# A change to a kernel

A Trainium2 kernel in Tile for eight cores. Each change is traced through the code before it is run; then its result is given, and at the end why.

## The reference

~~~python
import numpy as np
import jax
import jax.numpy as jnp
def _softmax(x, axis=-1):
    return jax.nn.softmax(x, axis=axis)
def _gelu(x):
    return jax.nn.gelu(x, approximate=True)
def _silu(x):
    return jax.nn.silu(x)
def _sigmoid(x):
    return jax.nn.sigmoid(x)
def _layernorm(x, axis=-1, eps=1e-5):
    m = jnp.mean(x, axis=axis, keepdims=True)
    v = jnp.var(x, axis=axis, keepdims=True)
    return (x - m) / jnp.sqrt(v + eps)
def _scatter_add(tgt, idx, src, axis=0):
    return tgt.at[idx].add(src)
def _segment_sum(src, seg, n):
    return jax.ops.segment_sum(src, seg, n)
kernel_name = 'mk_conv_preact_d1_conv_nhwc128_6d1b78'
def setup_float32(seed: int = 0):
    np.random.seed(seed)
    _w = jnp.asarray
    def _rec_inputs():
        import jax
        import jax.numpy as jnp
        _gk = jax.random.key(0)
        x = -0.000125 + 0.9999 * jax.random.normal(jax.random.fold_in(_gk, 1), (16, 64, 256, 128), jnp.float32)
        return x
    x = _rec_inputs()
    def _L0_conv_setup():
        import jax, jax.numpy as jnp
        import numpy as np
        NUM_HEAD = 2
        key = jax.random.key(0)
        k1, k2, k3 = jax.random.split(key, 3)
        B, G, L, C = (16, 64, 256, 128)
        x = jax.random.normal(k1, (B, G, L, C), dtype=jnp.float32)
        W_qkv = jax.random.normal(k2, (3 * C, C), dtype=jnp.float32) * C ** (-0.5)
        b_qkv = jax.random.normal(k3, (3 * C,), dtype=jnp.float32) * 0.02
        return {'x': x, 'W_qkv': W_qkv, 'b_qkv': b_qkv}
    _L0_conv_all = _L0_conv_setup()
    _L0_conv_in = {k: v for k, v in _L0_conv_all.items() if k in ('W_qkv', 'b_qkv', )}
    del _L0_conv_all
    return {
        "x": x,
        "L0_conv_W_qkv": _L0_conv_in["W_qkv"],
        "L0_conv_b_qkv": _L0_conv_in["b_qkv"],
    }
def reference_float32(x, L0_conv_W_qkv, L0_conv_b_qkv):
    import jax
    import jax.numpy as jnp
    def _L0_conv_ref(x, W_qkv, b_qkv):
        import jax, jax.numpy as jnp
        import numpy as np
        NUM_HEAD = 2
        B, G, L, C = x.shape
        H = NUM_HEAD
        c = C // H
        scale = C ** 0.5
        qkv = jnp.einsum('bglc,dc->bgld', x, W_qkv) + b_qkv
        qkv = qkv.reshape(B, G, L, 3, H, c).transpose(3, 0, 1, 4, 2, 5)
        q, k, v = (qkv[0], qkv[1], qkv[2])
        score = jnp.einsum('bghlc,bghmc->bghlm', q, k) / scale
        score = jax.nn.softmax(score, axis=-1)
        out = jnp.einsum('bghlm,bghmc->bghlc', score, v)
        out = out.transpose(0, 1, 3, 2, 4).reshape(B, G, L, C)
        return out
    def _gn(v, G=32, eps=1e-5):
        B_, H_, W_, C_ = v.shape
        g = v.reshape(B_, H_, W_, G, C_ // G)
        m = jnp.mean(g, axis=(1, 2, 4), keepdims=True)
        s = jnp.var(g, axis=(1, 2, 4), keepdims=True)
        return ((g - m) / jnp.sqrt(s + eps)).reshape(v.shape)
    def _ln_c(v, eps=1e-6):
        m = jnp.mean(v, axis=-1, keepdims=True)
        s = jnp.var(v, axis=-1, keepdims=True)
        return (v - m) / jnp.sqrt(s + eps)
    def _ln_t(v, eps=1e-5):
        m = jnp.mean(v, axis=-1, keepdims=True)
        s = jnp.var(v, axis=-1, keepdims=True)
        return (v - m) / jnp.sqrt(s + eps)
    def _to_tokens(v):
        B_, H_, W_, C_ = v.shape
        return v.reshape(B_, H_ * W_, C_)
    def _from_tokens(t, like):
        return t.reshape(like.shape)
    x = x + _L0_conv_ref(_gn(x), L0_conv_W_qkv, L0_conv_b_qkv)
    return x
_drawn_inputs = setup_float32
def setup_float32(seed=0):
    import zlib
    import numpy as np
    out = dict(_drawn_inputs(seed))
    spreads = {}
    factors = {}
    for name, (base, spread) in spreads.items():
        noise = np.random.default_rng([zlib.crc32(name.encode()), seed]).standard_normal(out[name].shape)
        drawn = base * np.exp(spread * noise) if base else spread * noise
        out[name] = jnp.asarray(drawn.astype(out[name].dtype))
    for name, factor in factors.items():
        out[name] = (out[name] * factor).astype(out[name].dtype)
    return out
def setup_inputs():
    return {k: jnp.asarray(v).astype(jnp.bfloat16) for k, v in setup_float32(0).items()}
def reference(**inputs):
    out = reference_float32(**{k: v.astype(jnp.float32) for k, v in inputs.items()})
    return jax.tree.map(lambda v: v.astype(jnp.bfloat16), out)
~~~

## The kernel

This version passes the check below.

~~~python
import concourse.bass as bass
import concourse.tile as tile
from concourse import mybir
from concourse.libnrt import PhysicalAddress, get_dma_mask_from_physical, logical_to_physical_core_id
from concourse.masks import make_identity
F32 = mybir.dt.float32
BF = mybir.dt.bfloat16
ALU = mybir.AluOpType
ACTF = mybir.ActivationFunctionType
AX = mybir.AxisListType
NC = 8
G8 = [list(range(NC))]
NBATCH = 16
GPC = 8
S = 3
V_BUFS = 3
N_UNITS = NBATCH * GPC // 2
rounds = [(0, 1), (1, 2), (2, 4)] + [(4 * b, 4 * b + 4) for b in range(1, NBATCH - 1)] + [(60, 62), (62, 63), (63, 64)]
round_of = {u: r for r, (lo, hi) in enumerate(rounds) for u in range(lo, hi)}
STAT_GROUPS = [[0], [1, 2], [3]] + [[b, b + 1] for b in range(4, NBATCH, 2)]
def input_shard_spec():
    return {}
def kernel(tc, ins, outs):
    nc = tc.nc
    x, W, bqkv = ins["x"], ins["L0_conv_W_qkv"], ins["L0_conv_b_qkv"]
    out = outs[0]
    B, G, L, C = x.shape
    scale = float(C) ** -0.5
    xv = x.rearrange("b g (p j) c -> b p g (j c)", j=2)
    ov = out.rearrange("b g (p j) c -> b p g (j c)", j=2)
    import contextlib
    with contextlib.ExitStack() as st:
        const = st.enter_context(tc.sbuf_pool(name="const", bufs=1))
        work = st.enter_context(tc.sbuf_pool(name="work", bufs=3))
        spool = st.enter_context(tc.sbuf_pool(name="spool", bufs=1))
        small = st.enter_context(tc.sbuf_pool(name="small", bufs=2))
        ps_s = st.enter_context(tc.psum_pool(name="ps_s", bufs=2))
        ps_o = st.enter_context(tc.psum_pool(name="ps_o", bufs=1))
        ps_a = st.enter_context(tc.psum_pool(name="ps_a", bufs=2))
        w_sb = const.tile([128, 3, 128], BF, name="w_sb")
        nc.scalar.dma_start(out=w_sb[:], in_=W.rearrange("(t d) c -> d t c", t=3))
        b_sb = const.tile([3, 128], BF, name="b_sb")
        nc.scalar.dma_start(out=b_sb[:], in_=bqkv.rearrange("(t d) -> t d", t=3))
        bv_row = const.tile([1, 128], BF, name="bv_row")
        nc.scalar.dma_start(out=bv_row[:], in_=bqkv[256:384].rearrange("(o d) -> o d", o=1))
        pid = nc.sync.snap(nc.sync.partition_id())
        g0 = nc.sync.snap(pid * GPC)
        xs = [const.tile([128, GPC, 256], BF, name=f"x{b}") for b in range(NBATCH)]
        for h in range(4):
            nc.sync.dma_start(out=xs[0][:, 2 * h:2 * h + 2, :], in_=xv[0][:, bass.ds(g0 + 2 * h, 2), :])
        is0 = nc.sync.snap(pid == 0)
        def load(b):
            nc.sync.dma_start(out=xs[b][:], in_=xv[b][:, bass.ds(g0, GPC), :])
        load(1)
        load(2)
        def gated_load(b):
            nc.vector.memset(xs[b][0:1, 0, 0:2], 0.0)
            load(b)
        warm = const.tile([128, 512], BF, name="warm")
        nc.vector.memset(warm[:], 0.0)
        ident = const.tile([128, 128], BF, name="ident")
        make_identity(nc, ident[:])
        identf = const.tile([128, 128], F32, name="identf")
        nc.vector.tensor_copy(identf[:], ident[:])
        blk = const.tile([128, 128], F32, name="blk")
        nc.vector.reduce_sum(
            blk[:, 0:32], ident[:].rearrange("p (g e) -> p g e", e=4), axis=AX.X)
        blk2 = const.tile([128, 32, 4], F32, name="blk2")
        nc.vector.tensor_copy(blk2[:], blk[:, 0:32].unsqueeze(2).to_broadcast([128, 32, 4]))
        n_el = float(4 * G * L)
        sel = const.tile([2 * NC, 2], F32, name="sel")
        nc.vector.reduce_sum(sel[:], identf[0:2 * NC, 0:2 * NC].rearrange("p (r t) -> p t r", t=2), axis=AX.X)
        nc.vector.tensor_scalar(sel[:], sel[:], 1.0 / n_el, None, op0=ALU.mult)
        ones_c = const.tile([128, 1], BF, name="ones_c")
        nc.vector.memset(ones_c[:], 1.0)
        ones_r = const.tile([1, 128], BF, name="ones_r")
        nc.vector.memset(ones_r[:], 1.0)
        mhalf = const.tile([128, 16], F32, name="mhalf")
        nc.gpsimd.memset(mhalf[:], -0.5)
        vbufs = []
        for i in range(V_BUFS):
            v = const.tile([128, 4, 2, 65], BF, name=f"v{i}")
            nc.gpsimd.memset(v[:, :, :, 64:65], 1.0)
            vbufs.append(v)
        wT = const.tile([128, 3, 128], BF, name="wT")
        bT = const.tile([128, 3], F32, name="bT")
        bv = const.tile([128, 128], F32, name="bv")
        def prepare_weights():
            pw = ps_a.tile([128, 1024], BF, name="pa", tag="pa")
            for t in range(3):
                nc.tensor.transpose(pw[:, t * 128:(t + 1) * 128], w_sb[:, t, :], ident[:])
            nc.vector.tensor_copy(wT[:].rearrange("p t d -> p (t d)"), pw[:, 0:384])
            pb = ps_a.tile([128, 1024], BF, name="pa", tag="pa")
            nc.tensor.transpose(pb[:, 0:3], b_sb[:], ident[0:3, 0:3])
            nc.vector.tensor_copy(bT[:], pb[:, 0:3])
            pbv = ps_a.tile([128, 512], F32, name="pa", tag="pa")
            nc.tensor.matmul(pbv[:, 0:128], lhsT=ones_r[:], rhs=bv_row[:], start=True, stop=True)
            nc.vector.tensor_copy(bv[:], pbv[:, 0:128])
        mv = const.tile([128, NBATCH, 2], F32, name="mv")
        acc = ps_o.tile([128, 2, 512], F32, name="acc")
        xt = acc[:].rearrange("p n f -> p (n f)").bitcast(BF).rearrange("p (n f) -> p n f", n=2)[:, :, 768:1024]
        SG = {}
        def gram_pe(gi, i):
            b = STAT_GROUPS[gi][i]
            pg = ps_a.tile([128, 512], F32, name="pa", tag="pa")
            n = GPC * 2
            for k in range(n):
                ch = xs[b][:, k // 2, (k % 2) * 128:(k % 2) * 128 + 128]
                nc.tensor.matmul(pg[:, 0:128], lhsT=ch, rhs=ch, start=(k == 0), stop=(k == n - 1), skip_group_check=True)
                nc.tensor.matmul(pg[:, 128:129], lhsT=ch, rhs=ones_c[:], start=False, stop=(k == n - 1), skip_group_check=True)
            SG["pg", b] = pg
        def gram_dve(gi, i):
            b = STAT_GROUPS[gi][i]
            pg = SG.pop(("pg", b))
            sm = small.tile([128, 2], F32, name="sm")
            dg = small.tile([128, 128], F32, name="dg")
            nc.vector.tensor_tensor(dg[:], pg[:, 0:128], identf[:], op=ALU.mult)
            nc.vector.tensor_copy(sm[:, 0:1], pg[:, 128:129])
            nc.vector.reduce_sum(sm[:, 1:2], dg[:], axis=AX.X)
            SG["sm", b] = sm
        def group_pe(gi, i):
            b = STAT_GROUPS[gi][i]
            pst = ps_a.tile([128, 512], F32, name="pa", tag="pa")
            nc.tensor.matmul(pst[0:2, 0:128], lhsT=SG.pop(("sm", b))[:], rhs=blk2[:].rearrange("p g e -> p (g e)"), start=True, stop=True)
            SG["pst", b] = pst
        def group_dve(gi, i):
            bs = STAT_GROUPS[gi]
            nb, b = len(bs), bs[i]
            if i == 0:
                SG["mine", gi] = spool.tile([2, nb, 128], F32, name=f"mine{gi}", tag=f"mine{nb}")
                SG["every", gi] = spool.tile([2 * NC, nb, 128], F32, name=f"every{gi}", tag=f"every{nb}")
            nc.vector.tensor_copy(SG["mine", gi][:, i, :], SG.pop(("pst", b))[0:2, 0:128])
        def send_stats(gi):
            mine, every = SG["mine", gi], SG["every", gi]
            with tc.collective(replica_groups=G8, shared_outs=[every[:]], sems=1, stream="stat") as cc:
                inc = cc.remote_dma_broadcast_einops(
                    every[:].rearrange("p n f -> p (n f)"), mine[:].rearrange("p n f -> p (n f)"),
                    remote_sem=cc.sems[0], repeat="R p f -> S (R p) f")
                cc.wait_inc(cc.sems[0], inc, acquire=[every[:]])
        def stats_pe(gi):
            every, bs = SG["every", gi], STAT_GROUPS[gi]
            pe = ps_a.tile([128, 512], F32, name="pa", tag="pa")
            for i in range(len(bs)):
                nc.tensor.matmul(pe[:, 2 * i:2 * i + 2], lhsT=every[:, i, :], rhs=sel[:], start=True, stop=True)
            SG["pe", gi] = pe
        def stats_fin(gi):
            bs = STAT_GROUPS[gi]
            nb = len(bs)
            m = small.tile([128, nb, 2], F32, name="m", tag=f"m{nb}")
            nc.vector.tensor_copy(m[:].rearrange("p n t -> p (n t)"), SG.pop(("pe", gi))[:, 0:2 * nb])
            eng = nc.gpsimd
            var = small.tile([128, nb], F32, name="var", tag=f"var{nb}")
            eng.tensor_tensor(var[:], m[:, :, 0], m[:, :, 0], op=ALU.mult)
            eng.tensor_tensor(var[:], m[:, :, 1], var[:], op=ALU.subtract)
            eng.tensor_scalar(var[:], var[:], 0.0, 1e-5, op0=ALU.max, op1=ALU.add)
            eng.tensor_tensor(mv[:, bs[0]:bs[0] + nb, 1], var[:], mhalf[:, 0:nb], op=ALU.pow)
            eng.tensor_copy(mv[:, bs[0]:bs[0] + nb, 0], m[:, :, 0])
        def gram(gi, i):
            for f in (gram_pe, gram_dve, group_pe, group_dve):
                f(gi, i)
        def finish_stats(gi):
            stats_pe(gi)
            stats_fin(gi)
        rz_all = const.tile([128, N_UNITS, 8], F32, name="rz_all")
        T = {}
        def tr(u):
            if u >= N_UNITS:
                return
            b, p = u // 4, u % 4
            for i in range(4):
                nc.tensor.transpose(xt[:, i // 2, (i % 2) * 128:(i % 2) * 128 + 128], xs[b][:, 2 * p + i // 2, (i % 2) * 128:(i % 2) * 128 + 128], ident[:])
        def norm(u):
            if u >= N_UNITS:
                return
            b = u // 4
            xn = work.tile([128, 512], BF, name="xn")
            nc.vector.tensor_scalar(xn[:].rearrange("p (n f) -> p n f", n=2), xt, mv[:, b, 0:1], mv[:, b, 1:2], op0=ALU.subtract, op1=ALU.mult)
            T["xn", u] = xn
        def k_pe(u):
            if u >= N_UNITS:
                return
            pk = ps_a.tile([128, 512], F32, name="pa", tag="pa")
            nc.tensor.matmul(pk[:], lhsT=wT[:, 1, :], rhs=T["xn", u][:], start=True, stop=True)
            T["pk", u] = pk
        def q_pe(u):
            if u >= N_UNITS:
                return
            pq = ps_a.tile([128, 512], F32, name="pa", tag="pa")
            nc.tensor.matmul(pq[:], lhsT=wT[:, 0, :], rhs=T["xn", u][:], start=True, stop=True)
            T["pq", u] = pq
        def k_act(u):
            if u >= N_UNITS:
                return
            k = work.tile([128, 512], BF, name="k")
            nc.scalar.activation(k[:], T.pop(("pk", u))[:], ACTF.Identity, bias=bT[:, 1:2])
            T["k", u] = k
        def q_dve(u):
            if u >= N_UNITS:
                return
            q = work.tile([128, 512], BF, name="q")
            nc.vector.tensor_scalar(q[:], T.pop(("pq", u))[:], bT[:, 0:1], None, op0=ALU.add)
            T["q", u] = q
        def v_pe(u):
            if u >= N_UNITS:
                return
            xn = T.pop(("xn", u))
            pv = ps_a.tile([128, 512], F32, name="pa", tag="pa")
            for i in range(4):
                nc.tensor.matmul(pv[:, i * 128:(i + 1) * 128], lhsT=xn[:, i * 128:(i + 1) * 128], rhs=wT[:, 2, :], start=True, stop=True)
            T["pv", u] = pv
        def v_dve(u):
            if u >= N_UNITS:
                return
            v = vbufs[u % V_BUFS]
            nc.vector.tensor_tensor(
                v[:, :, :, 0:64], T.pop(("pv", u))[:].rearrange("p (i h c) -> p i h c", i=4, h=2),
                bv[:].rearrange("p (o h c) -> p o h c", o=1, h=2).to_broadcast([128, 4, 2, 64]), op=ALU.add)
        def score(u, n):
            if u >= N_UNITS:
                return
            q, k = T["q", u], T["k", u]
            s = ps_s.tile([128, 2, 2, 256], F32, name="s")
            for m in range(2):
                for h in range(2):
                    nc.tensor.matmul(
                        s[:, h, m, :], lhsT=k[h * 64:h * 64 + 64, n * 256 + m * 128:n * 256 + m * 128 + 128],
                        rhs=q[h * 64:h * 64 + 64, n * 256:n * 256 + 256], start=True, stop=True)
            T["s", u, n] = s
        def expo(u, n):
            if u >= N_UNITS:
                return
            p = work.tile([128, 2, 2, 256], BF, name="p", bufs=4)
            nc.scalar.activation(p[:], T.pop(("s", u, n))[:], ACTF.Exp, scale=scale)
            T["p", u, n] = p
        def attend(u, n):
            if not 0 <= u < N_UNITS:
                return
            p, v = T.pop(("p", u, n)), vbufs[u % V_BUFS]
            for j in range(2):
                for h in range(2):
                    g = j * 2 + h
                    for m in range(2):
                        nc.tensor.matmul(
                            acc[:, n, g * 65:g * 65 + 65], lhsT=p[:, h, m, j * 128:j * 128 + 128],
                            rhs=v[:, n * 2 + m, h, :], start=(m == 0), stop=(m == 1))
        ov4 = acc[:, :, 0:260].rearrange("p n (g e) -> p n g e", e=65)
        def rz_of(u):
            return rz_all[:, u, :].rearrange("p (n g o) -> p n g o", n=2, o=1)
        def recip(u):
            if 0 <= u < N_UNITS:
                nc.vector.reciprocal(rz_of(u), ov4[:, :, :, 64:65])
        def divide(u):
            if 0 <= u < N_UNITS:
                t = work.tile([128, 2, 4, 64], F32, name="t", bufs=4)
                nc.vector.tensor_tensor(t[:], ov4[:, :, :, 0:64], rz_of(u).to_broadcast([128, 2, 4, 64]), op=ALU.mult)
                T["t", u] = t
        def residual(u):
            if not 0 <= u < N_UNITS:
                return
            b, pr = u // 4, u % 4
            r = round_of[u]
            lo = rounds[r][0]
            if u == lo:
                T["ot", r] = work.tile([128, GPC * 256], BF, name="ot")
            o_t = T["ot", r]
            nc.gpsimd.tensor_tensor(
                o_t[:, (u - lo) * 512:(u - lo + 1) * 512], T.pop(("t", u))[:].rearrange("p n g c -> p (n g c)"),
                xs[b][:, 2 * pr:2 * pr + 2, :].rearrange("p n f -> p (n f)"), op=ALU.add)
            if u == rounds[r][1] - 1:
                send_round(r, T.pop(("ot", r)))
        recv = [[const.tile([128, GPC * 256], BF, name=f"recv{s}_{k}") for k in range(NC - 1)] for s in range(S)]
        piggy = {}
        def send_round(r, o_t):
            lo, hi = rounds[r]
            gi = piggy.get(r)
            stat = [SG["every", gi][:]] if gi is not None else []
            b, p0, w = lo // 4, lo % 4, (hi - lo) * 512
            rs = recv[r % S]
            with tc.collective(replica_groups=G8, shared_outs=[t[:] for t in rs] + stat, sems=1 + len(stat), alternate_barrier_sems=True) as cc:
                if stat:
                    mine, every = SG["mine", gi], SG["every", gi]
                    inc = cc.remote_dma_broadcast_einops(
                        every[:].rearrange("p n f -> p (n f)"), mine[:].rearrange("p n f -> p (n f)"),
                        remote_sem=cc.sems[1], repeat="R p f -> S (R p) f")
                    cc.wait_inc(cc.sems[1], inc, acquire=stat)
                for arm in tc.SwitchCoreId([mybir.EngineType.Pool], n=128):
                    rank = arm.logical % NC
                    if rank == 0:
                        cc.wait_entry_barrier(synchronizes=[t[:] for t in rs])
                        n = 0
                        for lg in range(1, NC):
                            src = logical_to_physical_core_id(arm.logical + lg, 0, trn_type="TRN2")
                            n += bin(get_dma_mask_from_physical(src, arm.pa.phys)).count("1")
                        cc.wait_inc(cc.sems[0], n, acquire=[t[:] for t in rs])
                    else:
                        root = logical_to_physical_core_id(arm.logical - rank, 0, trn_type="TRN2")
                        mask = get_dma_mask_from_physical(arm.pa.phys, root)
                        cc.remote_dma(rs[rank - 1][:, 0:w], o_t[:, 0:w], remote_sem=cc.sems[0],
                                      pid=PhysicalAddress.from_phys(root).pnc, routing_id=arm.pa.rid, dma_engine_mask=mask)
            ng = 2 * (hi - lo)
            step = min(ng, 4)
            for k in range(NC):
                src = (o_t if k == 0 else rs[k - 1])[:, 0:w].rearrange("p (n f) -> p n f", f=256)
                gs = k * GPC + 2 * p0
                for i in range(0, ng, step):
                    nc.sync.dma_start(out=ov[b][:, gs + i:gs + i + step, :], in_=src[:, i:i + step, :], cond=is0)
        ET = mybir.EngineType
        pe_todo, dve_todo, end_todo = {}, {}, {}
        def plan(gi, grams, r, fin):
            for i, at in enumerate(grams):
                pe_todo.setdefault(at, []).append(lambda i=i: gram_pe(gi, i))
                dve_todo.setdefault(at, []).append(lambda i=i: gram_dve(gi, i))
                pe_todo.setdefault(at + 1, []).insert(0, lambda i=i: group_pe(gi, i))
                dve_todo.setdefault(at + 1, []).insert(0, lambda i=i: group_dve(gi, i))
            piggy[r] = gi
            pe_todo.setdefault(fin, []).insert(0, lambda: stats_pe(gi))
            dve_todo.setdefault(fin, []).insert(0, lambda: stats_fin(gi))
        plan(2, [2], 2, 7)
        plan(3, [5, 6], 3, 12)
        plan(4, [9, 10], 4, 18)
        plan(5, [15, 17], 6, 26)
        plan(6, [22, 25], 8, 34)
        plan(7, [30, 33], 10, 42)
        plan(8, [38, 41], 12, 50)
        loads = {u: u + 5 for u in range(6, NBATCH - 5)}
        def warm_up(n):
            wp = ps_s.tile([128, 2, 2, 256], F32, name="s")
            for _ in range(n):
                nc.tensor.matmul(wp[:, 0, :, :].rearrange("p m l -> p (m l)"), lhsT=warm[:, 0:128], rhs=warm[:], start=True, stop=True)
        with tc.manual_schedule(engines={ET.PE, ET.Activation, ET.DVE, ET.Pool}):
            warm_up(10)
            gram_pe(0, 0)
            warm_up(2)
            gram_dve(0, 0)
            group_pe(0, 0)
            group_dve(0, 0)
            send_stats(0)
            for b in range(3, 7):
                gated_load(b)
            prepare_weights()
            tr(0)
            gram_pe(1, 0)
            gram_dve(1, 0)
            warm_up(2)
            group_pe(1, 0)
            gram_pe(1, 1)
            group_dve(1, 0)
            gram_dve(1, 1)
            warm_up(2)
            group_pe(1, 1)
            group_dve(1, 1)
            warm_up(2)
            finish_stats(0)
            send_stats(1)
            warm_up(4)
            norm(0)
            for b in range(7, 11):
                gated_load(b)
            k_pe(0)
            q_pe(0)
            k_act(0)
            tr(1)
            q_dve(0)
            norm(1)
            score(0, 0)
            v_pe(0)
            tr(2)
            v_dve(0)
            k_pe(1)
            q_pe(1)
            k_act(1)
            norm(2)
            q_dve(1)
            tr(3)
            for u in range(N_UNITS + 1):
                if u == 1:
                    finish_stats(1)
                if u in loads:
                    gated_load(loads[u])
                attend(u - 1, 1)
                k_pe(u + 2)
                score(u, 1)
                q_pe(u + 2)
                expo(u, 0)
                recip(u - 1)
                norm(u + 3)
                divide(u - 1)
                residual(u - 1)
                k_act(u + 2)
                q_dve(u + 2)
                score(u + 1, 0)
                v_pe(u + 1)
                tr(u + 4)
                v_dve(u + 1)
                attend(u, 0)
                expo(u, 1)
                for todo in (pe_todo, dve_todo, end_todo):
                    for f in todo.get(u, ()):
                        f()
~~~

## The check

Each version is built for the chip and then run in the instruction-level simulator with its race detector on. The run must end, and the outputs must be finite and agree with the reference within bounds. A version can fail by a data race, a semaphore race, a deadlock, NaN or inf, wrong values, a read of memory that it has not written, or a refusal by the build. The simulator fills memory that was never written with NaN and refuses most reads of bytes that still belong to an earlier tile. Tile gives a tile its slot at its first write; tiles of one tag take their slots in the order in which the code first writes them, while other ready work may be reordered; a deadlock over slots is found when the kernel is built.

## Change 1, to the kernel above

~~~diff
--- before.py
+++ after.py
@@ -71,6 +71,8 @@
         sel = const.tile([2 * NC, 2], F32, name="sel")
         nc.vector.reduce_sum(sel[:], identf[0:2 * NC, 0:2 * NC].rearrange("p (r t) -> p t r", t=2), axis=AX.X)
         nc.vector.tensor_scalar(sel[:], sel[:], 1.0 / n_el, None, op0=ALU.mult)
+        diag = const.tile([128, 64], F32, name="diag")
+        nc.vector.tensor_tensor(diag[:], identf[:, 0:64], identf[:, 64:128], op=ALU.add)
         ones_c = const.tile([128, 1], BF, name="ones_c")
         nc.vector.memset(ones_c[:], 1.0)
         ones_r = const.tile([1, 128], BF, name="ones_r")
@@ -100,32 +102,33 @@
         acc = ps_o.tile([128, 2, 512], F32, name="acc")
         xt = acc[:].rearrange("p n f -> p (n f)").bitcast(BF).rearrange("p (n f) -> p n f", n=2)[:, :, 768:1024]
         SG = {}
-        def gram_pe(gi, i):
-            b = STAT_GROUPS[gi][i]
-            pg = ps_a.tile([128, 512], F32, name="pa", tag="pa")
-            n = GPC * 2
+        group_of = {b: gi for gi, bs in enumerate(STAT_GROUPS) for b in bs}
+        def gram_pe(b, h):
+            n = GPC
             for k in range(n):
-                ch = xs[b][:, k // 2, (k % 2) * 128:(k % 2) * 128 + 128]
-                nc.tensor.matmul(pg[:, 0:128], lhsT=ch, rhs=ch, start=(k == 0), stop=(k == n - 1), skip_group_check=True)
-                nc.tensor.matmul(pg[:, 128:129], lhsT=ch, rhs=ones_c[:], start=False, stop=(k == n - 1), skip_group_check=True)
-            SG["pg", b] = pg
-        def gram_dve(gi, i):
-            b = STAT_GROUPS[gi][i]
-            pg = SG.pop(("pg", b))
-            sm = small.tile([128, 2], F32, name="sm")
-            dg = small.tile([128, 128], F32, name="dg")
-            nc.vector.tensor_tensor(dg[:], pg[:, 0:128], identf[:], op=ALU.mult)
-            nc.vector.tensor_copy(sm[:, 0:1], pg[:, 128:129])
+                kk = h * n + k
+                ch = xs[b][:, kk // 2, (kk % 2) * 128:(kk % 2) * 128 + 128]
+                for e in range(2):
+                    half = ch[:, e * 64:e * 64 + 64]
+                    nc.tensor.matmul(acc[e * 64:e * 64 + 64, h, 260:324], lhsT=half, rhs=half, start=(k == 0), stop=(k == n - 1), skip_group_check=True)
+                nc.tensor.matmul(acc[:, h, 324:325], lhsT=ch, rhs=ones_c[:], start=False, stop=(k == n - 1), skip_group_check=True)
+        def gram_dve(b, h):
+            sm = small.tile([128, 2], F32, name="sm", bufs=4)
+            dg = small.tile([128, 64], F32, name="dg")
+            nc.vector.tensor_tensor(dg[:], acc[:, h, 260:324], diag[:], op=ALU.mult)
+            nc.vector.tensor_copy(sm[:, 0:1], acc[:, h, 324:325])
             nc.vector.reduce_sum(sm[:, 1:2], dg[:], axis=AX.X)
-            SG["sm", b] = sm
-        def group_pe(gi, i):
-            b = STAT_GROUPS[gi][i]
+            SG["sm", b, h] = sm
+        def group_pe(b):
+            sms = [SG.pop(("sm", b, h)) for h in range(2)]
             pst = ps_a.tile([128, 512], F32, name="pa", tag="pa")
-            nc.tensor.matmul(pst[0:2, 0:128], lhsT=SG.pop(("sm", b))[:], rhs=blk2[:].rearrange("p g e -> p (g e)"), start=True, stop=True)
+            for h in range(2):
+                nc.tensor.matmul(pst[0:2, 0:128], lhsT=sms[h][:], rhs=blk2[:].rearrange("p g e -> p (g e)"), start=(h == 0), stop=(h == 1))
             SG["pst", b] = pst
-        def group_dve(gi, i):
+        def group_dve(b):
+            gi = group_of[b]
             bs = STAT_GROUPS[gi]
-            nb, b = len(bs), bs[i]
+            nb, i = len(bs), bs.index(b)
             if i == 0:
                 SG["mine", gi] = spool.tile([2, nb, 128], F32, name=f"mine{gi}", tag=f"mine{nb}")
                 SG["every", gi] = spool.tile([2 * NC, nb, 128], F32, name=f"every{gi}", tag=f"every{nb}")
@@ -139,15 +142,13 @@
                 cc.wait_inc(cc.sems[0], inc, acquire=[every[:]])
         def stats_pe(gi):
             every, bs = SG["every", gi], STAT_GROUPS[gi]
-            pe = ps_a.tile([128, 512], F32, name="pa", tag="pa")
             for i in range(len(bs)):
-                nc.tensor.matmul(pe[:, 2 * i:2 * i + 2], lhsT=every[:, i, :], rhs=sel[:], start=True, stop=True)
-            SG["pe", gi] = pe
+                nc.tensor.matmul(acc[:, 1, 330 + 2 * i:332 + 2 * i], lhsT=every[:, i, :], rhs=sel[:], start=True, stop=True)
         def stats_fin(gi):
             bs = STAT_GROUPS[gi]
             nb = len(bs)
             m = small.tile([128, nb, 2], F32, name="m", tag=f"m{nb}")
-            nc.vector.tensor_copy(m[:].rearrange("p n t -> p (n t)"), SG.pop(("pe", gi))[:, 0:2 * nb])
+            nc.vector.tensor_copy(m[:].rearrange("p n t -> p (n t)"), acc[:, 1, 330:330 + 2 * nb])
             eng = nc.gpsimd
             var = small.tile([128, nb], F32, name="var", tag=f"var{nb}")
             eng.tensor_tensor(var[:], m[:, :, 0], m[:, :, 0], op=ALU.mult)
@@ -155,9 +156,6 @@
             eng.tensor_scalar(var[:], var[:], 0.0, 1e-5, op0=ALU.max, op1=ALU.add)
             eng.tensor_tensor(mv[:, bs[0]:bs[0] + nb, 1], var[:], mhalf[:, 0:nb], op=ALU.pow)
             eng.tensor_copy(mv[:, bs[0]:bs[0] + nb, 0], m[:, :, 0])
-        def gram(gi, i):
-            for f in (gram_pe, gram_dve, group_pe, group_dve):
-                f(gi, i)
         def finish_stats(gi):
             stats_pe(gi)
             stats_fin(gi)
@@ -306,22 +304,25 @@
                     nc.sync.dma_start(out=ov[b][:, gs + i:gs + i + step, :], in_=src[:, i:i + step, :], cond=is0)
         ET = mybir.EngineType
         pe_todo, dve_todo, end_todo = {}, {}, {}
-        def plan(gi, grams, r, fin):
-            for i, at in enumerate(grams):
-                pe_todo.setdefault(at, []).append(lambda i=i: gram_pe(gi, i))
-                dve_todo.setdefault(at, []).append(lambda i=i: gram_dve(gi, i))
-                pe_todo.setdefault(at + 1, []).insert(0, lambda i=i: group_pe(gi, i))
-                dve_todo.setdefault(at + 1, []).insert(0, lambda i=i: group_dve(gi, i))
+        def at(todo, u, f, *args):
+            todo.setdefault(u, []).append(lambda: f(*args))
+        def plan(gi, halves, r, fin):
             piggy[r] = gi
-            pe_todo.setdefault(fin, []).insert(0, lambda: stats_pe(gi))
-            dve_todo.setdefault(fin, []).insert(0, lambda: stats_fin(gi))
-        plan(2, [2], 2, 7)
-        plan(3, [5, 6], 3, 12)
-        plan(4, [9, 10], 4, 18)
-        plan(5, [15, 17], 6, 26)
-        plan(6, [22, 25], 8, 34)
-        plan(7, [30, 33], 10, 42)
-        plan(8, [38, 41], 12, 50)
+            for b, (h0, h1) in zip(STAT_GROUPS[gi], halves):
+                for h, u in enumerate((h0, h1)):
+                    at(pe_todo, u, gram_pe, b, h)
+                    at(dve_todo, u + 1, gram_dve, b, h)
+                at(end_todo, h1 + 2, group_pe, b)
+                at(end_todo, h1 + 2, group_dve, b)
+            at(end_todo, fin, stats_pe, gi)
+            at(end_todo, fin, stats_fin, gi)
+        plan(2, [(0, 1)], 2, 7)
+        plan(3, [(2, 3), (4, 5)], 3, 11)
+        plan(4, [(6, 7), (8, 9)], 4, 18)
+        plan(5, [(12, 14), (16, 18)], 7, 27)
+        plan(6, [(20, 22), (24, 26)], 9, 35)
+        plan(7, [(28, 30), (32, 34)], 11, 43)
+        plan(8, [(36, 38), (40, 42)], 13, 51)
         loads = {u: u + 5 for u in range(6, NBATCH - 5)}
         def warm_up(n):
             wp = ps_s.tile([128, 2, 2, 256], F32, name="s")
@@ -330,25 +331,31 @@
         with tc.manual_schedule(engines={ET.PE, ET.Activation, ET.DVE, ET.Pool}):
             warm_up(10)
             gram_pe(0, 0)
+            gram_pe(0, 1)
             warm_up(2)
             gram_dve(0, 0)
-            group_pe(0, 0)
-            group_dve(0, 0)
+            gram_dve(0, 1)
+            group_pe(0)
+            group_dve(0)
             send_stats(0)
             for b in range(3, 7):
                 gated_load(b)
             prepare_weights()
             tr(0)
             gram_pe(1, 0)
+            gram_pe(1, 1)
             gram_dve(1, 0)
-            warm_up(2)
-            group_pe(1, 0)
-            gram_pe(1, 1)
-            group_dve(1, 0)
             gram_dve(1, 1)
             warm_up(2)
-            group_pe(1, 1)
-            group_dve(1, 1)
+            group_pe(1)
+            group_dve(1)
+            gram_pe(2, 0)
+            gram_pe(2, 1)
+            gram_dve(2, 0)
+            gram_dve(2, 1)
+            warm_up(2)
+            group_pe(2)
+            group_dve(2)
             warm_up(2)
             finish_stats(0)
             send_stats(1)
~~~

### Trace

1. Hunks in the diff's order.
 - `diag`, a new [128, 64] F32 const tile made by one DVE add of two halves of `identf`.
 - `gram_pe(b, h)`: its output moves from a `pa` slot to `acc[.., h, 260:324]` and column 324. It covers 8 chunks per half-batch, as two M=64 matmuls plus the ones column.
 - `gram_dve(b, h)`: reads those columns; `sm` has `bufs=4`, `dg` is [128, 64].
 - `group_pe(b)`: accumulates two `sm` tiles into one `pst`. `group_dve(b)` derives `gi, i` from `group_of`.
 - `stats_pe`/`stats_fin`: columns 330..333 of bank 1 of `acc` replace a `pa` tile.
 - `gram` is deleted. `plan` now schedules halves, with new trips and new piggyback rounds.
 - Preamble: batches 0, 1, 2 are each done as two halves before the group step.

2. Columns of `acc`. The tile is [128, 2, 512] F32, so index `n` is a 2 KiB bank. `attend` writes `g * 65:g * 65 + 65`, that is 0..259. `xt` is bf16 768:1024 of each half, that is fp32 384..511. The gram takes 260..323 and 324; the stats take at most 330..333. The ranges are disjoint, and every output stays in one bank.

3. Do the hidden bits spoil the gram sums? For k=0, e=0 has `start=True` and clears bank h on quadrants 0 and 1; e=1 then clears quadrants 2 and 3. The Trainium skill's PSUM page states that the clear covers the whole bank, but only the quadrants written, so e=1 does not reset e=0's sums. The ones matmul comes third with `start=False`: its bits at column 324 are clear in all four quadrants, so it overwrites. For k=1..7 all three add. No other matmul falls inside the 24 of one `gram_pe`, because the code is in the `manual_schedule` block for PE, and MATMULs complete in program order.

4. Does a gram's start break another sum in the bank? `attend` issues m=0 then m=1 for each g back to back, so nothing is left open when `gram_pe` runs at the trip's end. Finished sums keep their data, since only bits are cleared. The same covers `stats_pe`: its second `start=True` clears bits of columns 330..331 but not their values. Transposes into `xt` have no sum to lose.

5. Operand legality. Output `acc[64:128, ...]` with M=64 starts at partition 64, a legal column position; lhsT and rhs are `xs` slices from partition 0 with K=128, so only one row tile is involved. The two column tiles may use one bank on disjoint partitions. `dg` takes one PSUM input and one SBUF input on DVE. The Pool chain in `stats_fin` reads `m`, in SBUF, so GpSimd never reads PSUM.

6. Arithmetic. For p<64 the diagonal sits at 260+p; for p>=64 the rows hold the product of channels 64..127, with diagonal at 260+(p-64). `diag` = `identf[:, 0:64] + identf[:, 64:128]` has its one at exactly p mod 64, and `identf` is written several lines earlier. Chunk `kk = h * 8 + k` runs 0..7 and 8..15, all 16. `group_pe` adds both halves (start at h=0, stop at h=1), so `sel`'s 1/n_el still fits.

7. Is a gram overwritten before DVE reads it? By hand: batch 3 half 0 is on PE at trip 0 and DVE at trip 1; half 1 on PE at 1 (other bank), DVE at 2. Batch 4 half 0 reuses bank 0 at trip 2, after the read at trip 1; half 1 reuses bank 1 at trip 3, where the read was at 2. Batch 5: 4 and 5, reads 5 and 6. Batch 6: 6 and 7. From plan 5 on, spacing is two trips. Reads precede rewrites in trace order, so Tile orders the rewrite behind the read; the tracker also serialises PE against DVE per bank of `acc`, which covers bank collisions with `recip`, `norm` and `divide`.

8. `sm` slots. At trip 5 `gram_dve(5, 0)` precedes `group_pe(4)`: live tiles are (4,0), (4,1), (5,0), three of four slots. At trip 7 the set is (5,0), (5,1), (6,0). No wait on a later release arises. `pa` has fewer users, and `pst` is consumed by the very next `group_dve`.

9. Is `mine` complete before its round? Round r is sent by the residual of its last unit, one trip later.
 - gi=2: group at 3; round 2 is (2,4), sent at trip 4.
 - gi=3: groups at 5 and 7; round 3 sent at 8.
 - gi=4: 9 and 11; round 4 sent at 12.
 - gi=5: 16 and 20; round 7 is (20,24), sent at 24.
 - gi=6: 24 and 28; round 9 sent at 32.
 - gi=7: 32 and 36; round 11 sent at 40.
 - gi=8: 40 and 44; round 13 sent at 48.
 Every one is written first, and each `fin` (7, 11, 18, 27, 35, 43, 51) follows the send.

10. Are statistics ready for `norm(u + 3)`? Batch 3 needs them at trip 9 (fin 7); batch 4 at 13 (11); 6 at 21 (18); 8 at 29 (27); 10 at 37 (35); 12 at 45 (43); 14 at 53 (51). `mv` is always written earlier.

11. Can one-slot tags `mine2`/`every2` deadlock? The tight case is gi=6: `group_dve(10)` at the end of trip 24 writes the slot of mine5, whose send is in `residual(23)` of the same trip, earlier in the code. That send depends on `divide(23)` and on peers reaching the same earlier point, never on the later DVE write. gi=7 at trip 32 and gi=8 at trip 40 have the same shape. `every4` arrives at trip 12 and `every3` was read at 11. All edges point backwards.

12. Names and loads. `gram_pe(0, 0)` now means batch 0, half 0; the preamble does batches 0, 1, 2, matching groups [0] and [1, 2], and `group_dve(1)` has i=0, so it creates the tiles. `SG["pe", ...]` has no reader left. `at` binds `f` and `args` per call, so no late-binding fault. `xs[11]` is loaded at trip 6 and used at 24; `xs[15]` is loaded at 10 and used at 40. SBUF grows by 256 B for `diag` and about 64 B for `sm`, against 512 B saved in `dg`.

13. Weighing. The riskiest new access is the two-half gram in a bank shared with `attend` and `xt`. It closes on `start=(k == 0)` clearing only its own quadrants, and on bank h being read one trip after it is written and before its reuse. No fault was found; the forecast is that the version passes, with the residual risk in builder checks not printed.

Verdict before the run: it passes the check (chance of passing: 86 in 100).

### Result

The version passed the check.

## Why change 1 passed

A near version produced NaN or inf:

~~~text
concourse.bass_interp.WorkerFailure: Worker process crashed during simulation: 1 (exit code 1), 2 (exit code 1), 3 (exit code 1), 4 (exit code 1), 5 (exit code 1), 6 (exit code 1), 7 (exit code 1), 8 (exit code 1)
Worker 1 raised bass_rust.NonfiniteError: dt.float32@s_2118_set:[[1024, 128], [1, 1024]]_acted has 64942 nonfinite elements, 49.54681396484375%
(The other workers' errors are in this exception's `raised`, and on stderr.)
~~~

From that version to this one:

~~~diff
--- before.py
+++ after.py
@@ -122,7 +122,8 @@
         def group_pe(b):
             sms = [SG.pop(("sm", b, h)) for h in range(2)]
-            for e in range(2):
-                for h in range(2):
-                    nc.tensor.matmul(acc[0:2, e, 260:324], lhsT=sms[h][:], rhs=blk2[:].rearrange("p g e -> p (g e)")[:, e * 64:e * 64 + 64], start=(h == 0), stop=(h == 1))
+            pst = ps_a.tile([128, 512], F32, name="pa", tag="pa")
+            for h in range(2):
+                nc.tensor.matmul(pst[0:2, 0:128], lhsT=sms[h][:], rhs=blk2[:].rearrange("p g e -> p (g e)"), start=(h == 0), stop=(h == 1))
+            SG["pst", b] = pst
         def group_dve(b):
             gi = group_of[b]
@@ -132,5 +133,5 @@
                 SG["mine", gi] = spool.tile([2, nb, 128], F32, name=f"mine{gi}", tag=f"mine{nb}")
                 SG["every", gi] = spool.tile([2 * NC, nb, 128], F32, name=f"every{gi}", tag=f"every{nb}")
-            nc.vector.tensor_copy(SG["mine", gi][:, i, :].rearrange("p (e f) -> p e f", e=2), acc[0:2, :, 260:324])
+            nc.vector.tensor_copy(SG["mine", gi][:, i, :], SG.pop(("pst", b))[0:2, 0:128])
         def send_stats(gi):
             mine, every = SG["mine", gi], SG["every", gi]
@@ -312,5 +313,5 @@
                     at(pe_todo, u, gram_pe, b, h)
                     at(dve_todo, u + 1, gram_dve, b, h)
-                at(end_todo, h1 + 1, group_pe, b)
+                at(end_todo, h1 + 2, group_pe, b)
                 at(end_todo, h1 + 2, group_dve, b)
             at(end_todo, fin, stats_pe, gi)
~~~

The place most likely to break is columns 260..323 of `acc`, which every gram half reuses. A half written by `at(pe_todo, u, gram_pe, b, h)` is read by `at(dve_todo, u + 1, gram_dve, b, h)`, and those columns of its bank are next rewritten at trip u+2 at the earliest; `attend` and `tr` rewrite other columns of the bank in between. Group sums stay out of those columns, in `pst`, and `group_dve` consumes them directly after `group_pe`.

The near version put the group sums into `acc[0:2, e, 260:324]` at trip h1+1 and read them at the end of h1+2. For batch 3 (halves at trips 0 and 1), `group_pe` at the end of trip 2 overwrote rows 0 and 1 of `gram_pe(4, 0)`, issued in trip 2 and not yet read. In trip 3, `gram_pe(4, 1)` overwrote the bank 1 group sums before `group_dve` copied them.

Ordered accesses can still carry the wrong bytes, so no race was reported. For batch 3, the half of `mine` for channels 64..127 then held raw gram rows 0 and 1 of `gram_pe(4, 1)`. Most of the square sums there are tiny or negative, so `var` falls towards its 1e-5 floor and the normalised values grow up to about 316 times; the scores likely overflow `Exp`. The message fits: a 128 by 1024 `s` result after activation, 64942 of 131072 elements non-finite, about half, as positive scores would give. It prints no trip or unit.

The trace in hindsight. Step 7 decided it, by walking gram halves of the loop from their write to their read and to the reuse of their bank; step 8 adds that `pst` "is consumed by the very next `group_dve`". Recounted, the 24 matmuls of step 3, the trips and rounds of steps 9 and 10, and the bytes of step 12 all hold. The trace did not ask what sharing the gram columns with group sums would do, the fault of the near version. The result settles the remaining doubt about builder checks that are not printed, named in step 13; for the chip it settles nothing.

To carry over. When a change moves several short-lived PSUM results into fixed columns of one long-lived tile, list for each result its write, its last read and the next write to those columns, since ordering by program order does not stop one result from replacing another still unread.
